# A change to a kernel

A Trainium2 kernel in raw Bass. Each change is traced through the code before it is run; then its result is given, and at the end why.

## The inputs

The reference program's inputs, by name, type and shape:

~~~text
x: float32 [12500, 256]
src: int32 [200000]
dst: int32 [200000]
L0_gnn_W: float32 [256, 256]
L0_gnn_att_src: float32 [4, 64]
L0_gnn_att_dst: float32 [4, 64]
L0_gnn_bias: float32 [256]
L0_gnn_ln_gamma: float32 [256]
L0_gnn_ln_beta: float32 [256]
L0_mix_w_norm1: float32 [256]
L0_mix_w_qkv: float32 [256, 768]
L0_mix_w_out: float32 [256, 256]
L0_mix_b_out: float32 [256]
L0_mix_w_norm2: float32 [256]
L0_ffn_gamma: float32 [256]
L0_ffn_beta: float32 [256]
L0_ffn_Wr: float32 [256, 8]
L0_ffn_br: float32 [8]
L0_ffn_W1: float32 [8, 256, 512]
L0_ffn_b1: float32 [8, 512]
L0_ffn_W2: float32 [8, 512, 256]
L0_ffn_b2: float32 [8, 256]
~~~

## The kernel

This version passes the check below. Parts that the changes do not touch are left out, as marked.

~~~python
from contextlib import ExitStack, contextmanager
import concourse.bass as bass
from concourse import mybir
P = 128
N = 12500
D = 256
E = 200000
TILES = (N + P - 1) // P
TAIL = N - (TILES - 1) * P
NP = TILES * P
GH = 4
GF = D // GH
MH = 8
MF = D // MH
C = D // P
SUM = D + GH
ROW = D + 2 * GH
WIDE = D + 4 * GH
G = 4
SPAN = G * P
SUPERS = -(-E // SPAN)
RING = 6
TURN = RING * G
TURNS = -(-SUPERS // RING)
# ... lines 25 to 32 stand in the diff
SPAN_BITS = SPAN.bit_length() - 1
assert all(x * INVERSE >> INVERSE_BITS == x // RING for x in range(SUPERS))
assert PAIRS % PAIR_RING == 0 and PAIRS <= 512 and SUPERS <= 512
EPART = 125
ECOL = E // EPART
NO_NODE = (1 << 15) - 1
SPREAD = 50.0
FAR = 1e30
EXPERTS = 8
HID = 512
# ... lines 43 to 49 left out
I32 = mybir.dt.int32
# ... lines 51 to 59 left out
def allocate(nc, ctx):
    def sb(name, shape, dt=F32):
        return ctx.enter_context(nc.sbuf_tensor(name, shape, dt))
# ... lines 63 to 65 left out
    s.src_table = nc.dram_tensor("src_table", [P * COLS, 1], I32).ap()
    s.dst_row = nc.dram_tensor("dst_row", [P * COLS, 1], I16).ap()
    s.src_placed = nc.dram_tensor("src_placed", [P * COLS, 1], I32).ap()
# ... lines 69 to 73 left out
    s.big = sb("big", [P, TILES * SUM])
    s.x_tiles = s.big[:, 0:(TILES + 1) * D].rearrange("p (t d) -> p t d", d=D)
    s.sums = s.big[:, :].rearrange("p (t d) -> p t d", d=SUM)
# ... lines 77 to 90 left out
    before = nc.snapshot_sems()
# ... lines 92 to 109 left out
def from_item(eng, sem, n, first, value):
    if not isinstance(n, int) or n >= first:
        eng.wait_ge(sem, value)
def fixed(eng, value):
    return value if isinstance(value, int) else eng.snap(value)
# ... lines 115 to 124 left out
def project(nc, s, x, src_table, dst_row, dst, W, att_src, att_dst, w_norm1, w_qkv):
    with ExitStack() as ctx:
        def sb(name, shape, dt=F32):
            return ctx.enter_context(nc.sbuf_tensor(name, shape, dt))
        def psum(name, shape):
            return ctx.enter_context(nc.psum_tensor(name, shape, F32))
# ... lines 131 to 155 left out
        probe = sb("probe", [P, 1], I32)
        found = sb("found", [P, 1], I32)
# ... lines 158 to 169 left out
        w_ready = sem("a_w_ready")
# ... lines 171 to 204 left out
        with nc.Block() as block:
# ... lines 206 to 231 left out
            def _(g):
# ... lines 233 to 248 left out
                g.tensor_scalar(s.valid[:, :], node_id[:, :], float(N), None, ALU.is_lt).then_inc(consts, 1)
# ... lines 250 to 253 left out
                while step:
                    g.tensor_scalar(cand[:, :], pos[:, :], float(step), None, ALU.add).then_inc(pool_step, 1)
                    g.wait_ge(pool_step, n + 1)
                    g.tensor_scalar(probe[:, :], cand[:, :], float(E), -1.0, ALU.min, ALU.add).then_inc(pool_step, 1)
                    g.tensor_scalar(inside[:, :], cand[:, :], float(E), float(step), ALU.is_le, ALU.mult).then_inc(pool_step, 1)
# ... lines 259 to 272 left out
            def _(v):
# ... lines 274 to 279 left out
                for c in range(C):
                    for a in range(2):
                        first = D + 2 * GH * a
                        v.tensor_reduce(w_ext[:, c, first:first + GH],
                                        att_w[:, 2 * c + a, :].rearrange("p (h f) -> p h f", h=GH), AX.X, ALU.add).then_inc(w_ready, 1)
                v.wait_ge(w_ready, 2 * C)
                for c in range(C):
                    for a in range(2):
                        first = D + 2 * GH * a
                        v.tensor_scalar(w_ext[:, c, first + GH:first + 2 * GH], w_ext[:, c, first:first + GH], 0.2, None,
                                        ALU.mult).then_inc(w_ready, 1)
                for c in range(C):
                    v.tensor_scalar(wq[:, c, :], wq[:, c, :], wn[:, c:c + 1], None, ALU.mult).then_inc(w_ready, 1)
# ... lines 293 to 356 left out
            def _(act):
# ... lines 358 to 361 left out
                def copy_rT(t, u):
                    act.wait_ge(rT_psum, t + 1)
                    act.activation(rT[:, u, :, :], ps_t[:, u, 0:D].rearrange("p (c n) -> p c n", c=C), ACT.Copy).then_inc(rT_ready, 1)
                copy_rT(0, 0)
                with act.Fori(0, TILES - 1, 2) as t0:
                    for u in range(2):
                        t = t0 + u
                        act.wait_ge(k_min, t + 1)
                        act.activation(values[:, u, :], ps_kv[:, u, D:2 * D], ACT.Copy).then_inc(v_ready, 1)
                        act.activation(k_exp[:, u, :], k_exp[:, u, :], ACT.Exp).then_inc(k_expd, 1)
                        act.wait_ge(q_min, t + 1)
                        act.activation(q_exp[:, u, :], q_exp[:, u, :], ACT.Exp).then_inc(q_expd, 1)
                        copy_rT(t + 1, 1 - u)
            @block.tensor
            def _(pe):
                pe.wait_ge(consts, 9)
                pe.wait_ge(w_ready, 5 * C)
                def transpose_r(t, u):
                    pe.wait_ge(r_ready, t + 1)
                    for c in range(C):
                        mm = pe.transpose(ps_t[:, u, c * P:(c + 1) * P], r[:, u, c * P:(c + 1) * P], s.ident[:, :])
                    mm.then_inc(rT_psum, 1)
# ... lines 384 to 389 left out
                with pe.Fori(0, TILES - 1, 2) as t0:
                    for u in range(2):
# ... lines 392 to 394 left out
                        for c in range(C):
                            mm = pe.matmul(ps_kv[:, u, :], rT[:, u, c, :], wq[:, c, D:3 * D], start=(c == 0), stop=(c == C - 1))
                        mm.then_inc(kv_psum, 1)
                        pe.wait_ge(q_free, t + 1)
                        for m in range(C):
                            for c in range(C):
                                mm = pe.matmul(ps_q[:, u, m * P:(m + 1) * P], wq[:, c, m * P:(m + 1) * P], rT[:, u, c, :],
                                               start=(c == 0), stop=(c == C - 1))
                        mm.then_inc(q_psum, 1)
                        pe.wait_ge(h_free, t + 1)
                        for c in range(C):
                            mm = pe.matmul(ps_h[:, 0:WIDE], rT[:, u, c, :], w_ext[:, c, :], start=(c == 0), stop=(c == C - 1))
                        mm.then_inc(h_psum, 1)
# ... lines 408 to 417 left out
def check_inputs(nc, s, dst):
    with ExitStack() as ctx:
        def sb(name, shape, dt=F32):
            return ctx.enter_context(nc.sbuf_tensor(name, shape, dt))
        here = sb("i_here", [P, ECOL], I32)
        behind = sb("i_behind", [P, ECOL], I32)
# ... lines 424 to 431 left out
        with nc.Block() as block:
            @block.sync
            def _(sp):
                rows = EPART - 1
                sp.dma_start(here[0:EPART, :], dst.rearrange("(p c) -> p c", p=EPART)).then_inc(dst_in, 16)
# ... lines 437 to 444 left out
            def _(v):
# ... lines 446 to 452 left out
                v.tensor_tensor(here[0:EPART, :], here[0:EPART, :], behind[0:EPART, :], ALU.subtract).then_inc(step, 1)
                v.wait_ge(step, 2)
                v.wait_ge(signs_ready, 1)
                v.tensor_reduce(signs[0:EPART, 0:1], here[0:EPART, :], AX.X, ALU.max).then_inc(signs_ready, 1)
# ... lines 457 to 463 left out
def faulty(eng, s, k):
    return eng.value_load(s.fault[0:1, k:k + 1], min_val=0, max_val=1)
def sort_by_window(nc, s, dst_table):
    with ExitStack() as ctx:
        def sb(name, shape, dt=F32):
            return ctx.enter_context(nc.sbuf_tensor(name, shape, dt))
        def sem(name):
            return nc.alloc_semaphore(name=name)
        every_src = sb("j_every_src", [P, COLS], I32)
        every_dst = sb("j_every_dst", [P, COLS], I32)
        window_i = sb("j_window_i", [P, COLS], I32)
        window = sb("j_window", [P, COLS])
        before = sb("j_before", [P, P])
        hot = sb("j_hot", [P, P])
# ... lines 478 to 485 left out
        entry = sb("j_entry", [P, 1])
        pos_i = sb("j_pos_i", [P, 1], I32)
        col_i = sb("j_col_i", [P, 1], I32)
        entry_i = sb("j_entry_i", [P, 1], I32)
        src_now = sb("j_src_now", [P, 1], I32)
        dst_now = sb("j_dst_now", [P, 1], I16)
        ps_rank = ctx.enter_context(nc.psum_tensor("j_ps_rank", [P, 512], F32))
        ps_count = ctx.enter_context(nc.psum_tensor("j_ps_count", [P, 512], F32))
# ... lines 494 to 496 left out
        hot_ready = sem("j_hot_ready")
# ... lines 498 to 502 left out
        with nc.Block() as block:
# ... lines 504 to 529 left out
            def _(pe):
                with pe.If(faulty(pe, s, 0) != 0):
                    with pe.Fori(0, COLS) as c:
                        pe.wait_ge(hot_ready, c + 1)
                        pe.matmul(ps_count[:, 0:P], s.ones[:, :], hot[:, :], start=True, stop=True).then_inc(counted, 1)
                    pe.wait_ge(masked, 2)
                    with pe.Fori(0, COLS) as c:
                        pe.wait_ge(hot_ready, c + (COLS + 1))
                        pe.matmul(ps_count[:, 0:P], s.ones[:, :], hot[:, :], start=True, stop=True)
                        pe.matmul(ps_rank[:, 0:P], before[:, :], hot[:, :], start=True, stop=True).then_inc(counted, 1)
            @block.vector
            def _(v):
                with v.If(faulty(v, s, 0) != 0):
# ... lines 543 to 547 left out
                    v.tensor_scalar(window[:, :], window_i[:, :], float(P - 1), None, ALU.min).then_inc(step, 1)
                    v.wait_ge(step, 4)
                    def one_hot(c):
                        v.tensor_scalar(hot[:, :], s.row_iota[:, :], window[:, bass.ds(c, 1)], None, ALU.is_equal).then_inc(hot_ready, 1)
                    with v.Fori(0, COLS) as c:
                        one_hot(c)
# ... lines 554 to 566 left out
                    def place_chunk(c, u, turn, n):
                        one_hot(c)
                        from_item(v, scattered[1 - u], c, 1, turn * 32 + 32 * u)
# ... lines 570 to 574 left out
                        v.tensor_tensor(own[:, :], place[:, :], hot[:, :], ALU.mult).then_inc(step, 1)
# ... lines 576 to 585 left out
                        v.scalar_tensor_tensor(part[:, :], col[:, :], -float(P), pos[:, :], ALU.mult, ALU.add).then_inc(step, 1)
                        v.wait_ge(step, n + 8)
                        v.scalar_tensor_tensor(entry[:, :], part[:, :], float(COLS), col[:, :], ALU.mult, ALU.add).then_inc(step, 1)
                        v.wait_ge(step, n + 9)
                        v.wait_ge(placed_parts, c * 2 + 2)
                        v.tensor_copy(entry_i[:, :], entry[:, :]).then_inc(placed, 1)
# ... lines 592 to 596 left out
def plan_pairs(nc, s, plan):
    with ExitStack() as ctx:
        def sb(name, shape, dt=F32):
            return ctx.enter_context(nc.sbuf_tensor(name, shape, dt))
        def sem(name):
            return nc.alloc_semaphore(name=name)
        past_i = sb("past_i", [P, 1], I32)
# ... lines 604 to 606 left out
        after = sb("after", [P, PAIRS])
        crossed = sb("crossed", [P, SUPERS + 1])
        super_f = sb("super_f", [1, PAIRS])
        turn_i = sb("turn_i", [1, PAIRS], I32)
# ... lines 611 to 613 left out
        ps_window = ctx.enter_context(nc.psum_tensor("plan_ps_window", [P, 512], F32))
        ps_crossed = ctx.enter_context(nc.psum_tensor("plan_ps_crossed", [P, 512], F32))
# ... lines 616 to 619 left out
        tables = sem("b_tables")
# ... lines 621 to 623 left out
        with nc.Block() as block:
# ... lines 625 to 631 left out
            def _(pe):
                pe.wait_ge(masks, 2)
                pe.matmul(ps_window[:, 0:PAIRS], s.ones[0:WINDOWS, :], after[0:WINDOWS, :], start=True, stop=True)
                pe.matmul(ps_crossed[:, 0:SUPERS + 1], s.ones[0:WINDOWS, :], crossed[0:WINDOWS, :], start=True, stop=True).then_inc(counted, 1)
            @block.vector
            def _(v):
                v.tensor_reduce(peak[:, :], s.scores[:, :, 0:GH].rearrange("p t h -> p h t"), AX.X, ALU.max).then_inc(peaked, 1)
                v.tensor_copy(past_i[:, :], s.past_edge[:, :]).then_inc(step, 1)
                v.wait_ge(step, 1)
                v.tensor_scalar(past_i[:, :], past_i[:, :], SPAN_BITS, None, ALU.arith_shift_right).then_inc(step, 1)
                v.wait_ge(step, 2)
                v.tensor_copy(past_super[:, :], past_i[:, :]).then_inc(step, 1)
                v.wait_ge(step, 3)
                v.tensor_tensor(end_pair[:, :], past_super[:, :], s.part_id[:, :], ALU.add).then_inc(step, 1)
                v.wait_ge(counts_set, 1)
                v.tensor_scalar(crossed[:, :], count[:, 0:SUPERS + 1], past_super[:, 0:1], None, ALU.is_gt).then_inc(masks, 1)
                v.wait_ge(step, 4)
                v.tensor_scalar(after[:, :], count[:, 0:PAIRS], end_pair[:, 0:1], None, ALU.is_gt).then_inc(masks, 1)
# ... lines 650 to 664 stand in the diff
                                peak_all[:, :].unsqueeze(1).to_broadcast([P, TILES, GH]), ALU.add).then_inc(shifted, 1)
                v.wait_ge(shifted, 2)
                v.scalar_tensor_tensor(s.shift[:, :, GH:2 * GH], sloped[:, :, :], 0.2, sloped[:, :, :],
                                       ALU.mult, ALU.max).then_inc(shifted, 1)
                v.memset(s.big[:, :], 0.0).then_inc(shifted, 1)
def shift_by_target(nc, s, plan):
    with ExitStack() as ctx:
        def sb(name, shape, dt=F32):
            return ctx.enter_context(nc.sbuf_tensor(name, shape, dt))
        def sem(name):
            return nc.alloc_semaphore(name=name)
        index = sb("l_index", [P, G], I32)
        targets = sb("l_targets", [P, SPAN], I16)
        rows = sb("l_rows", [P, G, ROW])
        away = sb("l_away", [P, G, P])
        wide = sb("l_wide", [P, G, GH, P])
        reach = sb("l_reach", [P, G, GH, P])
        best = sb("l_best", [P, GH, G])
        best_of = sb("l_best_of", [P, GH])
        peaks = sb("l_peaks", [P, TILES, GH])
        ps_wide = ctx.enter_context(nc.psum_tensor("l_ps_wide", [P, G, 512], F32))
        edges_in = sem("l_edges_in")
        rows_in = sem("l_rows_in")
        step = sem("l_step")
        wide_ready = sem("l_wide_ready")
        turned = sem("l_turned")
        folded = sem("l_folded")
        STEPS = 3 + 2 * G
        with nc.Block() as block:
            @block.sync
            def _(sp):
# ... lines 696 to 702 stand in the diff
                          .then_inc(edges_in, 16)
            @block.gpsimd
            def _(g):
                with g.If(faulty(g, s, 1) != 0):
                    with g.Fori(0, PAIRS) as n:
                        g.wait_ge(edges_in, n * 32 + 32)
                        g.sem_inc(s.wait_seen, 1)
                        for k in range(G):
                            g.indirect_dma_start(rows[:, k, :], None, s.node_rows,
                                                 bass.IndirectOffsetOnAxis(ap=index[:, k:k + 1], axis=0)).then_inc(rows_in, 16)
            @block.tensor
            def _(pe):
                with pe.If(faulty(pe, s, 1) != 0):
                    with pe.Fori(0, PAIRS) as n:
                        pe.wait_ge(wide_ready, n + 1)
                        for k in range(G):
                            for h in range(GH):
                                mm = pe.matmul(ps_wide[:, k, h * P:(h + 1) * P], wide[:, k, h, :], s.ident[:, :], start=True, stop=True)
                        mm.then_inc(turned, 1)
            @block.vector
            def _(v):
                with v.If(faulty(v, s, 1) != 0):
                    v.tensor_copy(peaks[:, :, :], s.scores[:, :, 0:GH]).then_inc(folded, 1)
                    with v.Fori(0, PAIRS) as n:
                        w = v.value_load(plan.window[0:1, bass.ds(n, 1)], min_val=0, max_val=WINDOWS - 1)
# ... lines 728 to 730 left out
                        v.tensor_scalar(away[:, :, :], targets[:, :].rearrange("p (g n) -> p g n", g=G), plan.node_id[:, bass.ds(n, 1)], -1.0,
                                        ALU.is_equal, ALU.add).then_inc(step, 1)
                        v.wait_ge(rows_in, n * (16 * G) + 16 * G)
                        v.tensor_copy(wide[:, :, :, :],
                                      rows[:, :, D:D + GH].unsqueeze(3).to_broadcast([P, G, GH, P])).then_inc(wide_ready, 1)
# ... lines 736 to 739 left out
                        for k in range(G):
                            v.tensor_tensor(reach[:, k, :, :], ps_wide[:, k, :].rearrange("p (h n) -> p h n", h=GH),
                                            away[:, k, :].unsqueeze(1).to_broadcast([P, GH, P]), ALU.add).then_inc(step, 1)
                        v.wait_ge(step, m + (2 + G))
                        for k in range(G):
                            v.tensor_reduce(best[:, :, k:k + 1], reach[:, k, :, :], AX.X, ALU.max).then_inc(step, 1)
                        v.wait_ge(step, m + (2 + 2 * G))
                        v.tensor_reduce(best_of[:, :], best[:, :, :], AX.X, ALU.max).then_inc(step, 1)
                        v.wait_ge(step, m + (3 + 2 * G))
                        mine = peaks[:, bass.ds(w, 1), :].rearrange("p t h -> p (t h)")
                        v.tensor_tensor(mine, mine, best_of[:, :], ALU.max).then_inc(folded, 1)
                    v.wait_ge(folded, PAIRS + 1)
                    v.tensor_tensor(peaks[:, :, :], peaks[:, :, :], s.scores[:, :, GH:2 * GH], ALU.add).then_inc(step, 1)
                    v.wait_ge(step, PAIRS * STEPS + 1)
                    v.scalar_tensor_tensor(s.shift[:, :, GH:2 * GH], peaks[:, :, :], 0.2, peaks[:, :, :],
                                           ALU.mult, ALU.max).then_inc(step, 1)
def attend_edges(nc, s, plan):
    with ExitStack() as ctx:
        def sb(name, shape, dt=F32):
            return ctx.enter_context(nc.sbuf_tensor(name, shape, dt))
        def sem(name):
            return nc.alloc_semaphore(name=name)
        index = sb("index", [P, 2, TURN], I32)
        targets = sb("targets", [P, RING, SPAN], I16)
        rows = sb("rows", [P, RING, G, ROW])
        ident_h = sb("ident_h", [P, P], BF16)
# ... lines 766 to 776 stand in the diff
        ps_sum = ctx.enter_context(nc.psum_tensor("ps_sum", [P, 2, 512], F32))
        zeros_set = sem("c_zeros_set")
        zeros_stored = sem("c_zeros_stored")
        index_in = [sem(f"c_index_in{b}") for b in range(2)]
        targets_in = [sem(f"c_targets_in{j}") for j in range(RING)]
        rows_in = [sem(f"c_rows_in{j}") for j in range(RING)]
        arrived = sem("c_arrived")
        slot_free = sem("c_slot_free")
        table_step = sem("c_table_step")
        table_ready = sem("c_table_ready")
        hotT_ready = sem("c_hotT_ready")
        turned = sem("c_turned")
        hot_ready = sem("c_hot_ready")
# ... lines 790 to 793 left out
        w_ready = sem("c_w_ready")
        msg_ready = sem("c_msg_ready")
        sum_psum = sem("c_sum_psum")
        sum_added = sem("c_sum_added")
        UNROLL = 2 * RING
        LOOPS = SUPERS // UNROLL
        KEEP = RING - 1
        with nc.Block() as block:
            @block.sync
            def _(sp):
                table = s.src_table.rearrange("(p c) o -> p (c o)", p=P)
                def fetch_targets(q, j):
                    sp.dma_start(targets[:, j, :], s.dst_row[bass.ds(q * SPAN, SPAN), :].rearrange("n o -> (n o)").partition_broadcast(P))\
# ... lines 807 to 809 left out
                def track(q, m, turn, more=True, more_index=True):
                    j = m % RING
                    sp.wait_ge(rows_in[j], turn * (16 * G) + 16 * G)
                    sp.wait_ge(targets_in[j], turn * 16 + 16)
                    sp.sem_inc(arrived, 1)
                    if isinstance(q, int) and q < KEEP:
                        return
                    weighed = sp.value_load(plan.pairs_before[0:1, bass.ds(q - (KEEP - 1), 1)], min_val=1, max_val=PAIRS)
                    sp.wait_ge(msg_ready, weighed)
                    sp.sem_inc(slot_free, 1)
                    if more:
                        fetch_targets(q + 1, (m + 1) % RING)
                    if more_index and j == RING - 1:
                        fetch_index(turn + 2, m // RING)
                fetch_index(0, 0)
                fetch_index(1, 1)
                for q in range(RING):
                    fetch_targets(q, q)
                for m in range(UNROLL):
                    track(m, m, m // RING)
                with sp.Fori(1, LOOPS) as i:
                    for m in range(UNROLL):
                        track(i * UNROLL + m, m, i * 2 + m // RING)
                for q in range(LOOPS * UNROLL, SUPERS):
                    track(q, q % UNROLL, q // RING, q + 1 < SUPERS, q // RING + 2 < TURNS)
            @block.gpsimd
            def _(g):
                g.memset(zeros[:, :, :], 0.0).then_inc(zeros_set, 1)
                def gather(q, m, two_turns):
                    j = m % RING
                    b = m // RING
# ... lines 841 to 843 left out
                    if not isinstance(q, int) or q >= RING:
                        g.wait_ge(slot_free, q - (RING - 1))
                        g.sem_inc(s.wait_seen, 1)
                    for k in range(G):
                        g.indirect_dma_start(rows[:, j, k, :], None, s.node_rows,
                                             bass.IndirectOffsetOnAxis(ap=index[:, b, j * G + k:j * G + k + 1], axis=0)).then_inc(rows_in[j], 16)
# ... lines 850 to 854 left out
                for q in range(LOOPS * UNROLL, SUPERS):
                    gather(q, q % UNROLL, q // UNROLL)
            def in_pairs(eng, steps, lag):
                in_step(eng, steps, lag, PAIRS, PAIR_HEAD, PAIR_RING)
            @block.vector
            def _(v):
                v.tensor_copy(ident_h[:, :], s.ident[:, :]).then_inc(table_ready, 1)
                v.tensor_tensor(reach[:, :, 0:GH], s.shift[:, :, 0:GH], s.shift[:, :, GH:2 * GH], ALU.subtract).then_inc(table_step, 1)
                v.scalar_tensor_tensor(reach[:, :, GH:2 * GH], s.shift[:, :, 0:GH], 0.2, s.shift[:, :, GH:2 * GH],
                                       ALU.mult, ALU.subtract).then_inc(table_step, 1)
                v.wait_ge(table_step, 2)
                for q in range(PARTS):
                    v.tensor_copy(reach_parts[:, :, q, :], reach[:, :, :]).then_inc(table_ready, 1)
                    if q + 1 < PARTS:
# ... lines 869 to 885 stand in the diff
                def leaky(n, j, turn):
# ... lines 887 to 917 stand in the diff
                    act.dma_start(s.expert_in[a * P:b * P, :].rearrange("(t p) d -> p t d", p=P), zeros[:, 0:b - a, :]).then_inc(zeros_stored, 16)
                in_pairs(act, [bound, copy_hot, weights], [1, 0, 1])
                act.wait_ge(zeros_stored, 16 * -(-EX_TILES // ZERO_TILES))
            @block.tensor
            def _(pe):
                pe.wait_ge(table_ready, 1 + PARTS)
                def turn_hot(n, j, turn):
                    pe.wait_ge(hotT_ready, n + 1)
                    from_item(pe, hot_ready, n, 2, n - 1)
# ... lines 927 to 934 stand in the diff
                            mm = pe.matmul(ps_tgt[:, j % 2, k * 2 * GH:(k + 1) * 2 * GH], hotT[:, j % 2, k * P:(k + 1) * P],
                                           reach_parts[:, bass.ds(w, 1), q, :].rearrange("p t k -> p (t k)"),
                                           start=(q == 0), stop=(q == PARTS - 1))
                    mm.then_inc(tgt_psum, 1)
                def sum_pair(n, j, turn):
                    pe.wait_ge(msg_ready, n + 1)
# ... lines 941 to 947 stand in the diff
def combine(nc, s, x, gat_bias, w_out, b_out):
    with ExitStack() as ctx:
        def sb(name, shape, dt=F32):
            return ctx.enter_context(nc.sbuf_tensor(name, shape, dt))
        def psum(name):
            return ctx.enter_context(nc.psum_tensor(name, [P, 2, 512], F32))
        def sem(name):
            return nc.alloc_semaphore(name=name)
        h_row = sb("h_row", [P, 2, ROW])
        q_in = sb("q_in", [P, 2, D])
# ... lines 958 to 976 left out
        loaded = [sem(f"d_loaded{u}") for u in range(2)]
# ... lines 978 to 992 left out
        with nc.Block() as block:
            @block.sync
            def _(sp):
# ... lines 996 to 999 left out
                def load(t, u, rows):
                    sp.wait_ge(tile_done, t + 1)
                    sp.dma_start(h_row[:, u, :], s.node_rows[bass.ds(t * P, P), :]).then_inc(loaded[u], 16)
                    sp.dma_start(q_in[:, u, :], s.queries[bass.ds(t * P, P), :]).then_inc(loaded[u], 16)
                    sp.dma_start(x_row[0:rows, u, :], x[bass.ds(t * P, rows), :]).then_inc(loaded[u], 16)
                with sp.Fori(0, TILES - 3, 2) as t0:
                    load(t0, 0, P)
                    load(t0 + 1, 1, P)
                load(TILES - 2, 0, P)
                load(TILES - 1, 1, TAIL)
# ... lines 1010 to 1020 left out
            def _(act):
                act.wait_ge(self_step, 4)
                act.activation(self_w[:, :, :], self_t[:, :, :], ACT.Exp).then_inc(self_exp, 1)
                def tile(t, t0, u, first):
                    act.wait_ge(loaded[u], 24 * t0 + 48)
                    act.wait_ge(tile_done, t + 1)
                    act.activation(xn[:, u, :], x_row[:, u, :], ACT.Identity, bias=s.ln_bias[:, bass.ds(t, 1)],
                                   scale=s.ln_scale[:, bass.ds(t, 1)]).then_inc(xn_ready, 1)
                    act.wait_ge(headsT_psum, t + 1)
                    act.activation(headsT[:, u, :, :], ps_at[:, u, 0:D].rearrange("p (c n) -> p c n", c=C),
                                   ACT.Copy).then_inc(headsT_ready, 1)
# ... lines 1032 to 1044 left out
            def _(pe):
                pe.wait_ge(w_in, 48)
                with pe.Fori(0, TILES - 1, 2) as t0:
                    for u in range(2):
# ... lines 1049 to 1051 left out
                        for c in range(C):
                            mm = pe.matmul(ps_a[:, u, c * (P + 4):(c + 1) * (P + 4)], q_in[:, u, c * P:(c + 1) * P], s.kv[:, c, :],
                                           start=True, stop=True)
                        mm.then_inc(attended, 1)
                        pe.wait_ge(heads_ready, t + 1)
                        for c in range(C):
                            mm = pe.transpose(ps_at[:, u, c * P:(c + 1) * P], heads[:, u, c * P:(c + 1) * P], s.ident[:, :])
                        mm.then_inc(headsT_psum, 1)
                        pe.wait_ge(headsT_ready, t + 1)
                        for c in range(C):
                            mm = pe.matmul(ps_o[:, u, 0:D], headsT[:, u, c, :], wo[:, c, :], start=(c == 0), stop=(c == C - 1))
                        mm.then_inc(out_psum, 1)
            @block.vector
            def _(v):
# ... lines 1066 to 1073 left out
                v.tensor_tensor(self_t[:, :, :], self_w[:, :, :], s.sums[:, :, D:SUM], ALU.add).then_inc(self_step, 1)
# ... lines 1075 to 1077 left out
                with v.Fori(0, TILES - 1, 2) as t0:
                    for u in range(2):
# ... lines 1080 to 1082 left out
                        def per_head(table):
                            return table[:, bass.ds(t, 1), :].rearrange("p t h -> p (t h)").unsqueeze(2).to_broadcast([P, GH, GF])
# ... lines 1085 to 1094 left out
                        for c in range(C):
                            mm = v.tensor_tensor(heads[:, u, c * P:(c + 1) * P].rearrange("p (j m) -> p j m", j=4),
                                                 att[:, c, 0:P].rearrange("p (j m) -> p j m", j=4),
                                                 z[:, 1, 4 * c:4 * c + 4].unsqueeze(2).to_broadcast([P, 4, MF]), ALU.mult)
                        mm.then_inc(heads_ready, 1)
# ... lines 1100 to 1115 left out
def join(nc, s, x, gamma, beta, w_norm2):
    with ExitStack() as ctx:
        def sb(name, shape, dt=F32):
            return ctx.enter_context(nc.sbuf_tensor(name, shape, dt))
# ... lines 1120 to 1139 left out
        loaded = [sem(f"e_loaded{u}") for u in range(2)]
# ... lines 1141 to 1154 left out
        with nc.Block() as block:
            @block.sync
            def _(sp):
# ... lines 1158 to 1161 left out
                def load(t, u, rows):
                    sp.wait_ge(tile_done, t + 1)
                    sp.dma_start(hh[:, u, :], s.mixed[bass.ds(t * P, P), :]).then_inc(loaded[u], 16)
                    sp.dma_start(x_row[0:rows, u, :], x[bass.ds(t * P, rows), :]).then_inc(loaded[u], 16)
                with sp.Fori(0, TILES - 3, 2) as t0:
                    load(t0, 0, P)
                    load(t0 + 1, 1, P)
                load(TILES - 2, 0, P)
                load(TILES - 1, 1, TAIL)
# ... lines 1171 to 1181 left out
            def _(act):
# ... lines 1183 to 1186 left out
                with act.Fori(0, TILES - 1, 2) as t0:
                    for u in range(2):
                        t = t0 + u
                        act.wait_ge(tile_done, t + 1)
                        act.activation(yl[:, u, :], s.sums[:, bass.ds(t, 1), 0:D].rearrange("p t d -> p (t d)"), ACT.Identity,
                                       bias=b_gat[:, bass.ds(t, 1)], scale=a_gat[:, bass.ds(t, 1)]).then_inc(yl_ready, 1)
                        act.wait_ge(loaded[u], 16 * t0 + 32)
                        act.activation(hr[:, u, :], hh[:, u, :], ACT.Copy, scale=a_mix[:, bass.ds(t, 1)]).then_inc(hr_ready, 1)
# ... lines 1195 to 1231 left out
def route(nc, s, gamma, beta, Wr, br):
    with ExitStack() as ctx:
        def sb(name, shape, dt=F32):
            return ctx.enter_context(nc.sbuf_tensor(name, shape, dt))
        def psum(name):
            return ctx.enter_context(nc.psum_tensor(name, [P, 2, 512], F32))
# ... lines 1238 to 1298 left out
        HALF = TILES // 2
        with nc.Block() as block:
# ... lines 1301 to 1327 left out
            def _(act):
# ... lines 1329 to 1333 left out
                def centre(t, u):
                    act.activation(centred[:, u, :], flat(s.sums, t, slice(0, D)), ACT.Identity,
                                   bias=b_in[:, bass.ds(t, 1)], scale=a_in[:, bass.ds(t, 1)]).then_inc(centred_ready, 1)
                def copy_rowsT(t, u):
                    act.wait_ge(rowsT_psum, t + 1)
                    act.activation(rowsT[:, u, :, :], ps_t[:, u, 0:D].rearrange("p (c n) -> p c n", c=C), ACT.Copy).then_inc(rowsT_ready, 1)
# ... lines 1340 to 1348 left out
                act.activation(odds[:, :], gap[:, :], ACT.Exp).then_inc(odds_ready, 1)
            @block.tensor
            def _(pe):
                pe.wait_ge(w_in, 64)
                with pe.Fori(0, TILES - 1, 2) as t0:
                    for u in range(2):
                        t = t0 + u
                        pe.wait_ge(rows_ready, t + 1)
                        for c in range(C):
                            mm = pe.transpose(ps_t[:, u, c * P:(c + 1) * P], rows[:, u, c * P:(c + 1) * P], s.ident[:, :])
                        mm.then_inc(rowsT_psum, 1)
                        pe.wait_ge(rowsT_ready, t + 1)
                        for c in range(C):
                            mm = pe.matmul(ps_l[:, u, 0:EXPERTS], rowsT[:, u, c, :], wr[:, c, :], start=(c == 0), stop=(c == C - 1))
                        mm.then_inc(logit_psum, 1)
                pe.wait_ge(consts, 6)
                pe.wait_ge(taken_ready, 1)
                for k in range(2):
                    part = taken[:, k * HALF:(k + 1) * HALF, :].rearrange("p t e -> p (t e)")
                    pe.matmul(ps_rank[:, k, 0:HALF * EXPERTS], earlier[:, :], part, start=True, stop=True)
                    mm = pe.matmul(ps_tot[:, k, 0:HALF * EXPERTS], s.ones[:, :], part, start=True, stop=True)
                mm.then_inc(ranked, 1)
            @block.vector
            def _(v):
# ... lines 1373 to 1405 left out
                def over_experts(a):
                    return a.unsqueeze(2).to_broadcast(TE)
                for k, table in enumerate((logits, work)):
                    done(v.tensor_reduce(best[:, k, :], table[:, :, :], AX.X, ALU.max))
                    done(v.tensor_tensor(work2[:, :, :], table[:, :, :], over_experts(best[:, k, :]), ALU.is_ge))
                    done(v.scalar_tensor_tensor(place[:, :, :], work2[:, :, :], -float(EXPERTS), lane[:, :, :], ALU.mult, ALU.add))
# ... lines 1412 to 1430 left out
                done(v.tensor_scalar(tiles_i[:, :], running[:, TILES - 1, :], float(P - 1), None, ALU.add))
# ... lines 1432 to 1439 left out
                done(v.scalar_tensor_tensor(place[:, :, :], tile_start[:, :].unsqueeze(1).to_broadcast(TE), float(P), work[:, :, :], ALU.mult, ALU.add))
# ... lines 1441 to 1443 left out
                done(v.tensor_copy(s.slot[:, :, :], slot_f[:, :, :]))
                for e in range(EXPERTS):
                    done(v.scalar_tensor_tensor(owner[:, 1 - e % 2, :], tile_id[:, :], tile_end[0:1, e:e + 1], owner[:, e % 2, :], ALU.is_ge, ALU.add))
                done(v.tensor_scalar(s.expert_of[:, :], owner[:, EXPERTS % 2, :], float(EXPERTS - 1), None, ALU.min))
def scatter_rows(nc, s):
    with ExitStack() as ctx:
        rows = ctx.enter_context(nc.sbuf_tensor("g_rows", [P, 4, D], F32))
        index = ctx.enter_context(nc.sbuf_tensor("g_index", [P, 4, 2], I32))
        loaded = [nc.alloc_semaphore(name=f"g_loaded{j}") for j in range(4)]
        scattered = [[nc.alloc_semaphore(name=f"g_scattered{j}_{k}") for k in range(2)] for j in range(4)]
        indexed = nc.alloc_semaphore(name="g_indexed")
        with nc.Block() as block:
            @block.sync
            def _(sp):
                def load(t, j, turn):
                    row = fixed(sp, t * P)
                    times = fixed(sp, turn * 16)
                    for k in range(2):
                        from_item(sp, scattered[j][k], t, 4, times)
                    sp.dma_start(rows[:, j, :], s.ffn_in[bass.ds(row, P), :]).then_inc(loaded[j], 16)
                in_step(sp, [load], [0], TILES, 6, 4)
            @block.gpsimd
            def _(g):
                def scatter(t, j, turn, count=P):
                    g.wait_ge(loaded[j], turn * 16 + 16)
                    g.sem_inc(s.wait_seen, 1)
                    g.tensor_copy(index[:, j, :], s.slot[:, :, bass.ds(t, 1)].rearrange("p k t -> p (k t)")).then_inc(indexed, 1)
# ... lines 1471 to 1482 left out
def run_experts(nc, s, W1, b1, W2, b2):
    with ExitStack() as ctx:
        def sb(name, shape, dt=F32):
            return ctx.enter_context(nc.sbuf_tensor(name, shape, dt))
        def psum(name):
            return ctx.enter_context(nc.psum_tensor(name, [P, 2, 512], F32))
# ... lines 1489 to 1503 left out
        loaded = [sem(f"x_loaded{j}") for j in range(EX_RING)]
# ... lines 1505 to 1514 left out
        def expert(eng, n):
            return eng.value_load(s.expert_of[0:1, bass.ds(n, 1)], min_val=0, max_val=EXPERTS - 1)
        with nc.Block() as block:
            @block.sync
            def _(sp):
# ... lines 1520 to 1525 left out
                def load(n, j, turn):
                    row = fixed(sp, n * P)
                    from_item(sp, rowsT_psum, n, EX_RING, n - EX_RING + 1)
                    sp.dma_start(rows[:, j, :], s.expert_in[bass.ds(row, P), :]).then_inc(loaded[j], 16)
# ... lines 1530 to 1533 left out
                in_tiles(sp, [load, store], [0, EX_HEAD])
# ... lines 1535 to 1538 left out
            def _(pe):
                pe.wait_ge(w_in, WEIGHTS)
                def turn_rows(n, j, turn):
                    pe.wait_ge(loaded[j], turn * 16 + 16)
                    from_item(pe, rowsT_ready, n, 2, n - 1)
                    for c in range(C):
                        mm = pe.transpose(ps_t[:, j % 2, c * P:(c + 1) * P], rows[:, j, c * P:(c + 1) * P], s.ident[:, :])
                    mm.then_inc(rowsT_psum, 1)
                def up(n, j, turn):
                    pe.wait_ge(w1_ready, n + 1)
                    pe.wait_ge(rowsT_ready, n + 1)
                    from_item(pe, act_ready, n, 2, n - 1)
                    for k in range(HC):
                        for c in range(C):
                            a = c * HID + k * P
                            mm = pe.matmul(ps_hT[:, j % 2, k * P:(k + 1) * P], w1_now[:, j % 2, a:a + P], rowsT[:, j % 2, c, :],
                                           start=(c == 0), stop=(c == C - 1))
                    mm.then_inc(hT_psum, 1)
                def down(n, j, turn):
                    e = expert(pe, n)
                    pe.wait_ge(act_ready, n + 1)
                    from_item(pe, out_ready, n, 2, n - 1)
                    for c in range(HC):
                        mm = pe.matmul(ps_out[:, j % 2, 0:D], actT[:, j % 2, c, :],
                                       w2[:, bass.ds(e, 1), c * D:(c + 1) * D].rearrange("p e n -> p (e n)"),
                                       start=(c == 0), stop=(c == HC - 1))
                    mm.then_inc(out_psum, 1)
# ... lines 1566 to 1578 left out
            def _(v):
# ... lines 1580 to 1583 left out
                def add_bias(n, j, turn):
                    e = expert(v, n)
                    v.wait_ge(out_psum, n + 1)
                    from_item(v, stored[j], n, EX_RING, turn * 16)
                    v.tensor_tensor(outs[:, j, :], ps_out[:, j % 2, 0:D], flat(b2_b, e, slice(0, D)), ALU.add).then_inc(out_ready, 1)
                def place_w1(n, j, turn):
                    e = expert(v, n)
                    from_item(v, hT_psum, n, 2, n - 1)
                    v.tensor_copy(w1_now[:, j % 2, :], w1[:, bass.ds(e, 1), :].rearrange("p e n -> p (e n)")).then_inc(w1_ready, 1)
                in_tiles(v, [copy_rowsT, place_w1, add_bias], [0, 0, 3])
def finish(nc, s, out):
    with ExitStack() as ctx:
        def sb(name, shape, dt=F32):
            return ctx.enter_context(nc.sbuf_tensor(name, shape, dt))
# ... lines 1598 to 1600 left out
        index = sb("k_index", [P, 4, 2], I32)
# ... lines 1602 to 1608 left out
        with nc.Block() as block:
            @block.gpsimd
            def _(g):
                def gather(t, j, turn):
                    count = TAIL if isinstance(t, int) and t == TILES - 1 else P
                    from_item(g, summed, t, 4, t - 3)
                    g.tensor_copy(index[:, j, :], s.slot[:, :, bass.ds(t, 1)].rearrange("p k t -> p (k t)")).then_inc(indexed, 1)
# ... lines 1616 to 1623 left out
            def _(v):
                def first(t, j, turn):
                    from_item(v, summed, t, 2, t - 1)
# ... lines 1627 to 1629 left out
                def second(t, j, turn):
                    v.wait_ge(halfway, t + 1)
                    from_item(v, stored[j], t, 4, turn * 16)
# ... lines 1633 to 1648 left out
def program(nc, x, src_table, dst_row, dst_table, dst, W, att_src, att_dst, gat_bias, ln_gamma, ln_beta, w_norm1, w_qkv, w_out, b_out, w_norm2,
            gamma, beta, Wr, br, W1, b1, W2, b2, out):
    with ExitStack() as ctx:
        def sb(name, shape, dt=F32):
            return ctx.enter_context(nc.sbuf_tensor(name, shape, dt))
        s = allocate(nc, ctx)
        s.fault = sb("fault", [P, 2], I32)
        s.state_mean = sb("state_mean", [P, TILES])
        s.state_var = sb("state_var", [P, TILES])
        s.slot = sb("slot", [P, 2, TILES], I32)
        s.weight = sb("weight", [P, 2, TILES])
        s.expert_of = sb("expert_of", [1, EX_TILES], I32)
        s.gat_stat = ctx.enter_context(nc.semaphore("gat_stat"))
        s.wait_seen = ctx.enter_context(nc.semaphore("wait_seen"))
        s.mix_stat = ctx.enter_context(nc.semaphore("mix_stat"))
        with stage(nc):
            project(nc, s, x, src_table, dst_row, dst, W, att_src, att_dst, w_norm1, w_qkv)
# ... lines 1666 to 1673 stand in the diff
            sort_by_window(nc, s, dst_table)
            plan_pairs(nc, s, plan)
            shift_by_target(nc, s, plan)
            attend_edges(nc, s, plan)
        with stage(nc), ExitStack() as stats_ctx:
            s.gat_stats = stats_ctx.enter_context(nc.sbuf_tensor("gat_stats", [P, TILES, 6], F32))
            s.mix_stats = stats_ctx.enter_context(nc.sbuf_tensor("mix_stats", [P, TILES, 6], F32))
            combine(nc, s, x, gat_bias, w_out, b_out)
            join(nc, s, x, ln_gamma, ln_beta, w_norm2)
# ... lines 1683 to 1713 left out
~~~

## The check

Each version is built for the chip and then run in the instruction-level simulator with its race detector on. The run must end, and the outputs must be finite and agree with the reference within bounds. A version can fail by a data race, a semaphore race, a deadlock, NaN or inf, wrong values, a read of memory that it has not written, or a refusal by the build. The simulator fills memory that was never written with NaN and refuses most reads of bytes that still belong to an earlier tile.

## Change 1, to the kernel above

~~~diff
--- before.py
+++ after.py
@@ -25,8 +25,10 @@
 COLS = TURNS * TURN
 WINDOWS = TILES
 PAIRS = SUPERS + WINDOWS - 1
-PAIR_RING = 4
+PAIR_RING = 8
 PAIR_HEAD = PAIR_RING
+MSGS = 4
+ENTRY = 4
 PARTS = 3
 INVERSE_BITS = 10
 INVERSE = -(-(1 << INVERSE_BITS) // RING)
@@ -650,15 +652,17 @@
                 v.wait_ge(counted, 1)
                 v.tensor_scalar(plan.node_id[:, :], ps_window[:, 0:PAIRS], float(P), s.part_id[:, 0:1], ALU.mult, ALU.add).then_inc(tables, 1)
                 v.tensor_copy(plan.window[0:1, :], ps_window[0:1, 0:PAIRS]).then_inc(tables, 1)
+                for k in (1, 3):
+                    v.tensor_copy(plan.entry[0:1, :, k], ps_window[0:1, 0:PAIRS]).then_inc(tables, 1)
                 v.tensor_tensor(plan.pairs_before[0:1, :], count[0:1, 0:SUPERS + 1], ps_crossed[0:1, 0:SUPERS + 1], ALU.add).then_inc(tables, 1)
                 v.tensor_tensor(super_f[0:1, :], count[0:1, 0:PAIRS], ps_window[0:1, 0:PAIRS], ALU.subtract).then_inc(step, 1)
                 v.wait_ge(step, 5)
-                v.tensor_scalar(plan.arrival[0:1, :], super_f[0:1, :], 1.0, None, ALU.add).then_inc(tables, 1)
+                v.tensor_scalar(plan.entry[0:1, :, 2], super_f[0:1, :], 1.0, None, ALU.add).then_inc(tables, 1)
                 v.tensor_scalar(turn_i[0:1, :], super_f[0:1, :], float(INVERSE), None, ALU.mult).then_inc(step, 1)
                 v.wait_ge(step, 6)
                 v.tensor_scalar(turn_i[0:1, :], turn_i[0:1, :], INVERSE_BITS, None, ALU.arith_shift_right).then_inc(step, 1)
                 v.wait_ge(step, 7)
-                v.scalar_tensor_tensor(plan.slot[0:1, :], turn_i[0:1, :], -float(RING), super_f[0:1, :], ALU.mult, ALU.add).then_inc(tables, 1)
+                v.scalar_tensor_tensor(plan.entry[0:1, :, 0], turn_i[0:1, :], -float(RING), super_f[0:1, :], ALU.mult, ALU.add).then_inc(tables, 1)
                 v.tensor_copy(s.shift[:, :, 0:GH], s.scores[:, :, GH:2 * GH]).then_inc(shifted, 1)
                 v.wait_ge(reduced, 1)
                 v.tensor_tensor(sloped[:, :, :], s.scores[:, :, GH:2 * GH],
@@ -696,7 +700,7 @@
                 with sp.If(faulty(sp, s, 1) != 0):
                     table = s.src_table.rearrange("(p c) o -> p (c o)", p=P)
                     with sp.Fori(0, PAIRS) as n:
-                        past = sp.value_load(plan.arrival[0:1, bass.ds(n, 1)], min_val=1, max_val=SUPERS)
+                        past = sp.value_load(plan.entry[0:1, bass.ds(n, 1), 2], min_val=1, max_val=SUPERS)
                         sp.wait_ge(folded, n + 1)
                         sp.dma_start(index[:, :], table[:, bass.ds(past * G - G, G)]).then_inc(edges_in, 16)
                         sp.dma_start(targets[:, :], s.dst_row[bass.ds(past * SPAN - SPAN, SPAN), :].rearrange("n o -> (n o)").partition_broadcast(P))\
@@ -766,11 +770,11 @@
         reach = sb("reach", [P, TILES, 2 * GH])
         reach_parts = sb("reach_parts", [P, TILES, PARTS, 2 * GH], BF16)
         hotT = sb("hotT", [P, 2, SPAN], BF16)
-        hot = sb("hot", [P, PAIR_RING, SPAN])
+        hot = sb("hot", [P, MSGS, SPAN])
         e2 = sb("e2", [P, 2, G, 2 * GH])
         e3 = sb("e3", [P, 2, G, GH])
         e4 = sb("e4", [P, 2, G, GH])
-        msg = sb("msg", [P, PAIR_RING, G, SUM])
+        msg = sb("msg", [P, MSGS, G, SUM])
         zeros = sb("c_zeros", [P, ZERO_TILES, D])
         ps_hot = ctx.enter_context(nc.psum_tensor("ps_hot", [P, 2, 1024], BF16))
         ps_tgt = ctx.enter_context(nc.psum_tensor("ps_tgt", [P, 2, 512], F32))
@@ -869,17 +873,24 @@
                         v.wait_ge(table_ready, q + 2)
                         v.tensor_tensor(reach[:, :, :], reach[:, :, :], reach_parts[:, :, q, :], ALU.subtract).then_inc(table_step, 1)
                         v.wait_ge(table_step, q + 3)
-                def slot(n):
-                    return v.value_load(plan.slot[0:1, bass.ds(n, 1)], min_val=0, max_val=RING - 1)
+                windows = [v.alloc_register(f"window{k}") for k in range(PAIR_RING)]
+                slots = [v.alloc_register(f"slot{k}") for k in range(4)]
+                arrivals = [v.alloc_register(f"arrival{k}") for k in range(2)]
+                unused = v.alloc_register("unused")
+                def slot(j):
+                    return v.snap(slots[j % 4], min_val=0, max_val=RING - 1)
+                def look_up(n, j, turn):
+                    v.load([slots[j % 4], windows[j], arrivals[j % 2], unused],
+                           plan.entry[0:1, bass.ds(n, 1), :].rearrange("o n k -> o (n k)"))
                 def one_hot(n, j, turn):
-                    past = v.value_load(plan.arrival[0:1, bass.ds(n, 1)], min_val=1, max_val=SUPERS)
-                    here = slot(n)
-                    v.wait_ge(arrived, past)
+                    here = slot(j)
+                    v.reg_alu(arrivals[j % 2], arrivals[j % 2], 1, ALU.max)
+                    v.wait_ge(arrived, v.snap(arrivals[j % 2], min_val=1, max_val=SUPERS))
                     from_item(v, tgt_psum, n, 2, n - 1)
                     v.tensor_scalar(hotT[:, j % 2, :], targets[:, bass.ds(here, 1), :].rearrange("p j n -> p (j n)"),
                                     plan.node_id[:, bass.ds(n, 1)], None, ALU.is_equal).then_inc(hotT_ready, 1)
                 def score(n, j, turn):
-                    here = slot(n)
+                    here = slot(j)
                     v.wait_ge(tgt_psum, n + 1)
                     v.tensor_tensor(e2[:, j % 2, :, :], rows[:, bass.ds(here, 1), :, D:ROW].rearrange("p j g k -> p (j g) k"),
                                     ps_tgt[:, j % 2, 0:G * 2 * GH].rearrange("p (g k) -> p g k", g=G), ALU.add).then_inc(scored, 1)
@@ -887,31 +898,32 @@
                     v.wait_ge(scored, n + 1)
                     v.tensor_tensor(e3[:, j % 2, :, :], e2[:, j % 2, :, 0:GH], e2[:, j % 2, :, GH:2 * GH], ALU.max).then_inc(e_ready, 1)
                 def weigh(n, j, turn):
-                    here = slot(n)
+                    here = slot(j)
                     v.wait_ge(w_ready, n + 1)
-                    v.tensor_tensor(msg[:, j, :, 0:D].rearrange("p g (h f) -> p g h f", h=GH),
+                    m = msg[:, j % MSGS, :, :]
+                    v.tensor_tensor(m[:, :, 0:D].rearrange("p g (h f) -> p g h f", h=GH),
                                     rows[:, bass.ds(here, 1), :, 0:D].rearrange("p j g (h f) -> p (j g) h f", h=GH),
-                                    msg[:, j, :, D:SUM].unsqueeze(3).to_broadcast([P, G, GH, GF]), ALU.mult).then_inc(msg_ready, 1)
+                                    m[:, :, D:SUM].unsqueeze(3).to_broadcast([P, G, GH, GF]), ALU.mult).then_inc(msg_ready, 1)
                 def add_sum(n, j, turn):
-                    w = v.value_load(plan.window[0:1, bass.ds(n, 1)], min_val=0, max_val=WINDOWS - 1)
+                    w = v.snap(windows[j], min_val=0, max_val=WINDOWS - 1)
                     v.wait_ge(sum_psum, n + 1)
                     from_item(v, sum_added, n, 1, n)
                     dest = s.sums[:, bass.ds(w, 1), :].rearrange("p t d -> p (t d)")
                     v.tensor_tensor(dest, dest, ps_sum[:, j % 2, 0:SUM], ALU.add).then_inc(sum_added, 1)
-                in_pairs(v, [score, add_sum, one_hot, leaky, weigh], [1, 4, 0, 1, 2])
+                in_pairs(v, [one_hot, add_sum, score, leaky, weigh, look_up], [1, 6, 2, 2, 3, 0])
             @block.scalar
             def _(act):
                 def copy_hot(n, j, turn):
                     act.wait_ge(turned, n + 1)
-                    from_item(act, sum_psum, n, PAIR_RING, n - (PAIR_RING - 1))
-                    act.activation(hot[:, j, :], ps_hot[:, j % 2, 0:SPAN], ACT.Copy).then_inc(hot_ready, 1)
+                    from_item(act, sum_psum, n, MSGS, n - (MSGS - 1))
+                    act.activation(hot[:, j % MSGS, :], ps_hot[:, j % 2, 0:SPAN], ACT.Copy).then_inc(hot_ready, 1)
                 def bound(n, j, turn):
                     act.wait_ge(e_ready, n + 1)
                     act.activation(e4[:, j % 2, :, :], e3[:, j % 2, :, :], ACT.Relu, scale=-1.0).then_inc(e_bounded, 1)
                 def weights(n, j, turn):
                     act.wait_ge(e_bounded, n + 1)
-                    from_item(act, sum_psum, n, PAIR_RING, n - (PAIR_RING - 1))
-                    act.activation(msg[:, j, :, D:SUM], e4[:, j % 2, :, :], ACT.Exp, scale=-1.0).then_inc(w_ready, 1)
+                    from_item(act, sum_psum, n, MSGS, n - (MSGS - 1))
+                    act.activation(msg[:, j % MSGS, :, D:SUM], e4[:, j % 2, :, :], ACT.Exp, scale=-1.0).then_inc(w_ready, 1)
                 act.wait_ge(zeros_set, 1)
                 for a in range(0, EX_TILES, ZERO_TILES):
                     b = min(a + ZERO_TILES, EX_TILES)
@@ -927,8 +939,11 @@
                     for k in range(G):
                         mm = pe.transpose(ps_hot[:, j % 2, k * P:(k + 1) * P], hotT[:, j % 2, k * P:(k + 1) * P], ident_h[:, :])
                     mm.then_inc(turned, 1)
+                windows = [pe.alloc_register(f"pe_window{k}") for k in range(4)]
                 def target_scores(n, j, turn):
-                    w = pe.value_load(plan.window[0:1, bass.ds(n, 1)], min_val=0, max_val=WINDOWS - 1)
+                    if j % 4 == 0:
+                        pe.load(windows, plan.window[0:1, bass.ds(n, 4)])
+                    w = pe.snap(windows[j % 4], min_val=0, max_val=WINDOWS - 1)
                     from_item(pe, scored, n, 2, n - 1)
                     for k in range(G):
                         for q in range(PARTS):
@@ -941,7 +956,7 @@
                     pe.wait_ge(hot_ready, n + 1)
                     from_item(pe, sum_added, n, 2, n - 1)
                     for k in range(G):
-                        mm = pe.matmul(ps_sum[:, j % 2, 0:SUM], hot[:, j, k * P:(k + 1) * P], msg[:, j, k, :],
+                        mm = pe.matmul(ps_sum[:, j % 2, 0:SUM], hot[:, j % MSGS, k * P:(k + 1) * P], msg[:, j % MSGS, k, :],
                                        start=(k == 0), stop=(k == G - 1))
                     mm.then_inc(sum_psum, 1)
                 in_pairs(pe, [turn_hot, target_scores, sum_pair], [0, 0, 3])
@@ -1666,8 +1681,7 @@
         with stage(nc), ExitStack() as plan_ctx:
             plan = Plan()
             plan.window = plan_ctx.enter_context(nc.sbuf_tensor("window", [1, PAIRS], I32))
-            plan.arrival = plan_ctx.enter_context(nc.sbuf_tensor("arrival", [1, PAIRS], I32))
-            plan.slot = plan_ctx.enter_context(nc.sbuf_tensor("ring_slot", [1, PAIRS], I32))
+            plan.entry = plan_ctx.enter_context(nc.sbuf_tensor("pair_entry", [1, PAIRS, ENTRY], I32))
             plan.pairs_before = plan_ctx.enter_context(nc.sbuf_tensor("pairs_before", [1, SUPERS + 1], I32))
             plan.node_id = plan_ctx.enter_context(nc.sbuf_tensor("pair_node_id", [P, PAIRS], F32))
             check_inputs(nc, s, dst)
~~~

### Trace

1. The diff, hunk by hunk.
 - Constants: PAIR_RING and PAIR_HEAD go from 4 to 8; MSGS = 4 and ENTRY = 4 are new.
 - plan_pairs: writes `plan.entry[0:1, :, k]` for k = 0 (slot), 1 and 3 (window), 2 (arrival); `tables` gets two more increments.
 - shift_by_target: SP reads `plan.entry[..., 2]`.
 - attend_edges buffers: `hot` and `msg` are sized by MSGS.
 - Vector queue: 15 registers, a new `look_up`, new order and lags.
 - Scalar queue: `hot` and `msg` slots become `j % MSGS`, and waits use MSGS.
 - Tensor queue: one load of four windows, and `j % MSGS` in `sum_pair`.
 - program: `plan.entry` [1, PAIRS, 4] I32 replaces two tables.

2. Constants. SUPERS = ceil(200000/512) = 391, WINDOWS = 98, PAIRS = 488. `PAIRS % PAIR_RING` is 488 % 8 = 0, so the assert holds. After a head of 8, 480 trips remain, which is 60 rounds of 8. The body of `in_step` is left out. Its visible arguments are the engine, steps, lags, count, head and ring. The largest lag is 6, below the head of 8.

3. Is every word of `plan.entry` written before it is read? Fields 1 and 3 come from `ps_window` after `v.wait_ge(counted, 1)`. Field 2 comes from `super_f` after step 5, and field 0 after step 7, each over all 488 columns. Field 3 only fills the load into `unused`, yet it is written too. The readers are in later Blocks. The outputs are I32 in SBUF at stride 4; those of fields 1 and 3 have one PSUM input, which Vector may read.

4. Does the larger `tables` count upset a wait? No printed line waits on `tables`, and the left-out lines of plan_pairs are unchanged. With 7 increments instead of 5, a threshold of 5 could only matter inside that Block, and no printed reader there uses the tables.

5. Register lifetimes on Vector. Trip t runs one_hot(t-1), add_sum(t-6), score(t-2), leaky(t-2), weigh(t-3), look_up(t).
 - `slots[t % 4]` is overwritten at trip t. Its previous owner is t-4, last used by weigh(t-4) at trip t-1.
 - `arrivals[t % 2]` held t-2, used by one_hot at trip t-1.
 - `windows[t % 8]` held t-8, used by add_sum at trip t-2.
 - Trip 0 only looks up item 0, and trip 1 runs one_hot(0) with it loaded. At trip 8 look_up(8) rewrites windows[0], used at trip 6. At the end, trip 488 runs one_hot(487) with slots[3], loaded at trip 487; add_sum(487) runs at trip 493 with windows[7].
 Each use calls `snap` afresh, so no cached value outlives a rewrite. The `reg_alu` max with 1 leaves arrivals of 1..391 unchanged.

6. Tensor windows. `target_scores` has lag 0 and loads at j = 0 and 4; the last load is n = 484, covering 484..487, in bounds. The four registers are consumed at n..n+3 before the next load.

7. Ring consistency: 8 is a multiple of 4 and of 2, so `j % MSGS` equals n % 4 and `j % 2` equals n % 2. `copy_hot` of item n waits `sum_psum >= n - 3`, so items up to n-4 are summed before hot[n % 4] is rewritten. `weights` does the same for msg. `weigh(n)` waits `w_ready >= n + 1` and inherits that order.

8. `leaky` waits only on `scored`. Can it overwrite e3 while Scalar's bound(n-2) still reads it? leaky(n) is at trip n+2, and weigh(n-2) is at trip n+1, waiting `w_ready >= n - 1`. That means weights(n-2), which itself waits on bound(n-2), has finished. The same wait covers e2, since score(n) is also at trip n+2, and e4 by way of e_ready. The move from lags 1/2 to 2/3 kept this distance.

9. hotT and the PSUM pairs. one_hot(n) waits `tgt_psum >= n - 1`, so target_scores(n-2) is done and turn_hot(n-2), which precedes it on the in-order Tensor queue, is too. `turn_hot` waits hot_ready n-1 before reusing its ps_hot bank; `target_scores` waits scored n-1; `sum_pair` waits sum_added n-1. Opposite parities lie in separate 2 KiB banks.

10. Does the new order deadlock? Follow trip t.
 - one_hot(t-1) needs tgt(t-3). That needs score(t-5) from trip t-3, and before it sum_pair(t-7), needing weigh(t-7) from trip t-4 and add_sum(t-9) from trip t-3.
 - add_sum(t-6) needs sum_pair(t-6), in Tensor trip t-3. Ahead of it are turn_hot(t-3), fed by one_hot(t-3) at trip t-2, and target_scores(t-3), fed by score(t-5). It also needs weigh(t-6) from trip t-3 and add_sum(t-8) from trip t-2.
 - score(t-2) needs tgt(t-2): one_hot(t-2) ran at trip t-1, score(t-4) at trip t-2, and copy_hot(t-4) needs turn_hot(t-4) and sum_pair(t-8).
 - weigh(t-3) needs weights(t-3) on Scalar. That sits behind copy_hot(t-2) in Scalar trip t-2, which needs turn_hot(t-2), fed by one_hot at t-1, and sum_psum >= t-5, that is sum_pair(t-6), shown reachable. bound(t-3) needs leaky(t-3) from trip t-1. turn_hot(t-2) needs hot_ready t-3, copy_hot(t-4), earlier on Scalar.
 All are behind the waiter, so no cycle appears.

11. Arrival path. one_hot(n) of super q needs gather(q), which waits slot_free q-5, given by track(q-1), which waits for the pairs of supers up to q-6. Each super has at least one pair, so that is at most weigh(n-6), at trip n-3, before one_hot(n) at trip n+1. `msg_ready` still counts weigh in order, so the row and target slots are not refilled early; score and one_hot of an item precede its weigh.

12. add_sum at lag 6 still waits `sum_added >= n` before its read-modify-write of `s.sums`.

13. Space. `entry` takes 488*16 = 7808 bytes against 3904 removed, so +3904; hot and msg keep four slots. The zeros size and several tables are left out, so no total can be formed. Fifteen live registers are added on Vector and four on Tensor; the Trainium skill does not say how many an engine has. Multi-register loads read four contiguous words of one partition.

14. Weighing. No race, stale register or cycle was found. The riskiest new access is the register reuse in `look_up`, closed by its place last in the trip with rings 4, 8 and 2 against last uses at lags 3, 6 and 1. What remains is a possible build refusal over registers or space. The forecast is a pass.

Verdict before the run: it passes the check (chance of passing: 85 in 100).

### Result

The version was refused by the build.

~~~text
loaded_wait: it waits on a semaphore against a value that is loaded from memory and that nothing bounds; a chip waits for ever on a negative one: load it with value_load(min_val=, max_val=), which asserts them, or wait against max(value, 0): ['DVE_DVE_arrival0_snap_2593', 'DVE_DVE_arrival0_snap_2635', 'DVE_DVE_arrival0_snap_2713', 'DVE_DVE_arrival0_snap_2801', 'DVE_DVE_arrival0_snap_2928', 'DVE_DVE_arrival0_snap_3052', 'DVE_DVE_arrival0_s
~~~

## Trying a fix

`loaded_wait` says that a semaphore wait uses a loaded value that nothing bounds. The names `DVE_DVE_arrival0_snap_...` belong to `v.wait_ge(arrived, v.snap(arrivals[j % 2], min_val=1, max_val=SUPERS))` on the Vector queue; the list is cut in an eighth name, so `arrival1` is likely in the rest. Change 1 replaced `value_load` by a plain `v.load` in `look_up`. Its words are 1..391, and `reg_alu` clamps in place, but the build accepts neither that clamp nor the snap's bounds as a bound on the loaded register. A repair must give the wait a bound that the build recognises, such as an asserted one. `value_load` on `plan.entry[..., 2]` does so, as the SP queue already does. The other snaps feed addresses, not waits, so slot and window stay in the shared load.

~~~diff
--- before.py
+++ after.py
@@ -876,15 +876,14 @@
                 windows = [v.alloc_register(f"window{k}") for k in range(PAIR_RING)]
                 slots = [v.alloc_register(f"slot{k}") for k in range(4)]
-                arrivals = [v.alloc_register(f"arrival{k}") for k in range(2)]
-                unused = v.alloc_register("unused")
+                unused = [v.alloc_register(f"unused{k}") for k in range(2)]
                 def slot(j):
                     return v.snap(slots[j % 4], min_val=0, max_val=RING - 1)
                 def look_up(n, j, turn):
-                    v.load([slots[j % 4], windows[j], arrivals[j % 2], unused],
+                    v.load([slots[j % 4], windows[j], unused[0], unused[1]],
                            plan.entry[0:1, bass.ds(n, 1), :].rearrange("o n k -> o (n k)"))
                 def one_hot(n, j, turn):
                     here = slot(j)
-                    v.reg_alu(arrivals[j % 2], arrivals[j % 2], 1, ALU.max)
-                    v.wait_ge(arrived, v.snap(arrivals[j % 2], min_val=1, max_val=SUPERS))
+                    past = v.value_load(plan.entry[0:1, bass.ds(n, 1), 2], min_val=1, max_val=SUPERS)
+                    v.wait_ge(arrived, past)
                     from_item(v, tgt_psum, n, 2, n - 1)
                     v.tensor_scalar(hotT[:, j % 2, :], targets[:, bass.ds(here, 1), :].rearrange("p j n -> p (j n)"),
~~~

The wait now takes a value that `value_load` asserts to lie in 1..SUPERS, the form that the passing version used on this queue. The same strided word is already read so on SP, and field 2 is written for all 488 pairs in an earlier Block. Named Vector registers fall from 15 to 14 and SBUF is unchanged. The remaining risk is a fault hidden behind the build's refusal, such as register pressure or a race; a pass is likely. Chance of passing: 85 in 100.

The patched version passed the check.

The run confirms that an asserted bound on the waited value satisfies the check; it was not run on a chip. The plan's values are all positive and the wait uses the same number before and after the patch, so the patch removes no wait on a negative value: it only gives the build a bound that it recognises. It does not show that 15 named registers would fit. The patch gives up arrival's place in the shared load: each pair needs a second load, and fields 2 and 3 go to `unused`. The text before the patch says "cut in an eighth name"; six names are whole and the seventh is cut.

## Why change 1 failed

The rule comes from the message: a semaphore wait may not use a loaded value that nothing bounds. Before the change, `v.value_load(plan.arrival[...], min_val=1, max_val=SUPERS)` protected this wait, in one of the two forms that the message accepts. Why the in-place max did not count is not shown; a likely reason is that `arrivals[j % 2]` is also the target of the plain load. The plan writes 1 to 391, so the number waited on is the same in the failing and the patched version.

On a chip. The build refuses this version, so no program exists and nothing reaches a chip.

The trace in hindsight. Step 5 met the deciding line and closed it on values: "The `reg_alu` max with 1 leaves arrivals of 1..391 unchanged." It took for granted that a clamp which changes nothing at run time needs no further question, and never asked why the line exists or whether the build could recognise it. The diff hinted at the answer: `value_load(min_val=1, max_val=SUPERS)` guarding the wait was replaced by a raw `v.load`, and one register was both load target and clamp result.

Step 14 did name a build refusal as the remaining risk, but over registers or space. The refusal names neither. The patched version keeps the tables and buffers of change 1 and passed, so space was no obstacle. It has one named Vector register fewer, so it does not settle whether all 15 would fit.

Step 13 stands in its bytes: 7808 against 3904 removed. The ring, lag and lifetime arguments of steps 5 to 12 are not contradicted. The patched version, with the same lags and rings, passed; it no longer keeps the arrival in a register from `look_up`.

To carry over. Wherever a semaphore wait uses a value loaded from memory, check that the value has a bound that the build recognises, above all when a bounded `value_load` is replaced by a raw load. Clamping the loaded register in place and giving bounds to `snap` did not satisfy the build here; loading that one word with `value_load` did. The message also names a wait against `max(value, 0)`.
